# A change to a kernel

A Trainium2 kernel in Tile for eight cores. Each change is traced through the code before it is run; then its result is given, and at the end why.

## The inputs

From the reference program:

~~~python
kernel_name = 'mk_seq_postln_d1_jaxref_r8_7f47a7'
~~~

The reference program's inputs, by name, type and shape, before any split over the cores:

~~~text
L0_attn_x_BSE: bfloat16 [4, 1024, 128]
L0_attn_w_q: bfloat16 [128, 16, 64]
L0_attn_w_k: bfloat16 [128, 16, 64]
L0_attn_w_v: bfloat16 [128, 16, 64]
L0_attn_w_o: bfloat16 [128, 16, 64]
L0_ffn_W_exp: bfloat16 [128, 512]
L0_ffn_b_exp: bfloat16 [512]
L0_ffn_up_weights: bfloat16 [9, 256, 2, 2]
L0_ffn_up_bias: bfloat16 [512]
L0_ffn_down_weights: bfloat16 [9, 256, 2, 2]
L0_ffn_W_con: bfloat16 [512, 128]
L0_ffn_b_con: bfloat16 [128]
L0_ffn_down_bias: bfloat16 [128]
~~~

## The kernel

This version passes the check below.

~~~python
from contextlib import ExitStack
import concourse.bass as bass
from concourse import mybir
from concourse.libnrt import PhysicalAddress, get_dma_mask_from_physical, logical_to_physical_core_id
from concourse.masks import make_identity
BF = mybir.dt.bfloat16
F32 = mybir.dt.float32
I32 = mybir.dt.int32
ALU = mybir.AluOpType
ACT = mybir.ActivationFunctionType
AX = mybir.AxisListType
PSUM = bass.MemoryType.PSUM
EPS = 1e-5
EROOT = (0.03564453125, (128 * EPS) ** 0.5 - 0.03564453125)
RG = [list(range(8))]
def input_shard_spec():
    return {
        "L0_attn_x_BSE": (("core_a", "core_b"), None, None),
        "L0_attn_w_q": (None, "hbm", None),
        "L0_attn_w_k": (None, "hbm", None),
        "L0_attn_w_v": (None, "hbm", None),
        "L0_attn_w_o": (None, "hbm", None),
    }
def kernel(tc, ins, outs):
    nc = tc.nc
    out = outs[0]
    x = ins["L0_attn_x_BSE"]
    with ExitStack() as es:
        cst = es.enter_context(tc.tile_pool(name="cst", bufs=1))
        wrk = es.enter_context(tc.tile_pool(name="wrk", bufs=4))
        ptp = es.enter_context(tc.tile_pool(name="ptp", bufs=6))
        sps = es.enter_context(tc.tile_pool(name="sps", bufs=2, space=PSUM))
        ops = es.enter_context(tc.tile_pool(name="ops", bufs=2, space=PSUM))
        mps = es.enter_context(tc.tile_pool(name="mps", bufs=2, space=PSUM))
        def misc(name="misc", dt=F32):
            nmisc[0] += 1
            early = nmisc[0] <= 10 and nmisc[0] % 2 == 0
            return (ops if early else mps).tile([128, 512] if dt == F32 else [128, 1024], dt, name=name, tag="o" if early else "misc")
        nmisc = [0]
        ident = cst.tile([128, 128], BF, name="ident")
        make_identity(nc, ident[:])
        xk = cst.tile([128, 8, 128], BF, name="xk")
        wq = cst.tile([128, 512], BF, name="wq")
        wk = cst.tile([128, 512], BF, name="wk")
        wv = cst.tile([128, 512], BF, name="wv")
        wo = cst.tile([128, 512], BF, name="wo")
        def load_heads(eng, dst, key):
            eng.dma_start(out=dst[:], in_=ins[key][:, :, :].rearrange("e h k -> e (h k)"))
        nc.sync.dma_start(out=xk[:, 0:2, :], in_=x[0, 0:256, :].rearrange("(j p) d -> p j d", p=128))
        load_heads(nc.scalar, wk, "L0_attn_w_k")
        load_heads(nc.sync, wq, "L0_attn_w_q")
        load_heads(nc.scalar, wv, "L0_attn_w_v")
        nc.sync.dma_start(out=xk[:, 2:8, :], in_=x[0, 256:1024, :].rearrange("(j p) d -> p j d", p=128))
        load_heads(nc.sync, wo, "L0_attn_w_o")
        rank = nc.sync.partition_id()
        pid = nc.partition_id()
        par = pid % 2
        chunk = pid // 2
        other = chunk * 2 + (1 - par)
        nc.scalar.preload_act_table(ACT.Exp)
        wz = cst.tile([128, 128], BF, name="wz")
        nc.vector.memset(wz[:], 0.0)
        va = cst.tile([128, 8, 8, 65], BF, name="va")
        nc.gpsimd.memset(va[:, :, :, 64:65], 1.0)
        bw = [ins["L0_ffn_up_weights"], ins["L0_ffn_down_weights"]]
        wst = [cst.tile([128, 2, 2 ** s * 4], BF, name=f"wst{s}") for s in range(7)]
        for s in range(7):
            r = 2 ** s
            n = 64 // r
            for side in range(2):
                src = bw[side][s, bass.ds(chunk * 64, 64), :, :].rearrange("(n w) a b -> n (w a b)", w=r)
                nc.sync.dma_start(out=wst[s][:, side, :], in_=src.unsqueeze(1).to_broadcast([n, 2 * r, 4 * r]))
        w7 = cst.tile([128, 2, 2, 4], BF, name="w7")
        w8 = cst.tile([128, 2, 2, 4], BF, name="w8")
        for side in range(2):
            nc.sync.dma_start(out=w7[:, side, :, :], in_=bw[side][7, :, :, :].rearrange("(n p) a b -> p n (a b)", p=128))
            nc.sync.dma_start(out=w8[:, side, :, :], in_=bw[side][8, :, :, :].rearrange("(n p) a b -> p n (a b)", p=128))
        wexp = cst.tile([128, 128], BF, name="wexp")
        nc.sync.dma_start(out=wexp[:], in_=ins["L0_ffn_W_exp"][:, bass.ds(chunk * 128, 128)])
        wcon = cst.tile([128, 4, 128], BF, name="wcon")
        nc.sync.dma_start(out=wcon[:], in_=ins["L0_ffn_W_con"][:, :].rearrange("(c p) d -> p c d", p=128))
        bexp = cst.tile([128, 1], BF, name="bexp")
        upb = cst.tile([128, 4], BF, name="upb")
        brow = cst.tile([128, 129], BF, name="brow")
        nc.gpsimd.memset(brow[:], 0.0)
        nc.gpsimd.memset(brow[0:1, 128:129], EROOT[0])
        nc.gpsimd.memset(brow[32:33, 128:129], EROOT[1])
        with nc.allow_non_contiguous_dma(reason="small bias columns"):
            nc.sync.dma_start(out=bexp[:], in_=ins["L0_ffn_b_exp"][bass.ds(chunk * 128, 128)].rearrange("(p o) -> p o", o=1))
            nc.sync.dma_start(out=upb[:], in_=ins["L0_ffn_up_bias"][:].rearrange("(c p) -> p c", p=128))
        nc.sync.dma_start(out=brow[0:1, 0:128], in_=ins["L0_ffn_b_con"][:].rearrange("(o d) -> o d", o=1))
        nc.sync.dma_start(out=brow[1:2, 0:128], in_=ins["L0_ffn_down_bias"][:].rearrange("(o d) -> o d", o=1))
        cent = cst.tile([128, 128], BF, name="cent")
        nc.gpsimd.tensor_scalar(out=cent[:], in0=ident[:], scalar1=1.0, scalar2=-1.0 / 128, op0=ALU.mult, op1=ALU.add)
        hcent = cst.tile([128, 128], BF, name="hcent")
        nc.gpsimd.tensor_scalar(out=hcent[:], in0=ident[:], scalar1=0.5, scalar2=-1.0 / 256, op0=ALU.mult, op1=ALU.add)
        nhalf = cst.tile([128, 4], F32, name="nhalf")
        nc.gpsimd.memset(nhalf[:], -0.5)
        ones2 = cst.tile([128, 128], BF, name="ones2")
        nc.gpsimd.memset(ones2[:], 1.0)
        xT = cst.tile([128, 1024], BF, name="xT")
        qT = cst.tile([128, 4, 1024], BF, name="qT")
        kT = cst.tile([128, 4, 1024], BF, name="kT")
        def evac(eng, dst, src):
            if eng == "a":
                nc.scalar.copy(dst, src)
            else:
                nc.vector.tensor_copy(dst, src)
        def proj_x(t, eng):
            ps = misc("xtp", BF)
            for b in range(2):
                nc.tensor.transpose(ps[:, b * 128:(b + 1) * 128], xk[:, 2 * t + b, :], ident[:])
            evac(eng, xT[:, 256 * t:256 * t + 256], ps[:, 0:256])
        def proj_qk(t, w, dst, hp0, n, eng):
            ps = misc("qkp")
            for i in range(n):
                hp = hp0 + i
                nc.tensor.matmul(ps[:, i * 256:(i + 1) * 256], lhsT=w[:, hp * 128:(hp + 1) * 128], rhs=xT[:, 256 * t:256 * t + 256], start=True, stop=True)
            evac(eng, dst[:, hp0:hp0 + n, 256 * t:256 * t + 256], ps[:, 0:n * 256].rearrange("p (n q) -> p n q", n=n))
        def proj_v(j, eng):
            ps = misc("vp")
            nc.tensor.matmul(ps[:], lhsT=xT[:, j * 128:(j + 1) * 128], rhs=wv[:], start=True, stop=True)
            evac(eng, va[:, j, :, 0:64], ps[:].rearrange("p (h k) -> p h k", h=8))
        woT = cst.tile([128, 4, 128], BF, name="woT")
        def proj_wo():
            ps = misc("wop")
            for c in range(4):
                nc.tensor.matmul(ps[:, c * 128:(c + 1) * 128], lhsT=wo[:, c * 128:(c + 1) * 128], rhs=cent[:], start=True, stop=True)
            nc.vector.tensor_copy(woT[:].rearrange("p a b -> p (a b)"), ps[:])
        def projections(t):
            e = "v"
            return [
                lambda: proj_x(t, e),
                lambda: proj_qk(t, wq, qT, 0, 2, e),
                lambda: proj_qk(t, wk, kT, 0, 2, e),
                lambda: proj_v(2 * t, e),
                lambda: proj_v(2 * t + 1, e),
                lambda: proj_qk(t, wq, qT, 2, 2, e),
                lambda: proj_qk(t, wk, kT, 2, 2, e),
            ]
        class Unit:
            pass
        units = []
        for t in range(4):
            for hp in range(4):
                order = list(range(t))
                order.insert(0 if t == 1 and hp == 3 else min(t, 1), None)
                for k, jp in enumerate(order):
                    u = Unit()
                    u.t, u.hp, u.jp = t, hp, jp
                    u.diag = jp is None
                    u.first = k == 0
                    u.last = k == t
                    units.append(u)
        def s_mm(u):
            t, hp = u.t, u.hp
            ps = sps.tile([128, 2, 512], F32, name="s", tag="s")
            p = ptp.tile([128, 2, 512], BF, name="pt", tag="pt")
            def mm(dst, hh, j, q0, n):
                r0 = hh * 64
                nc.tensor.matmul(dst, lhsT=kT[r0:r0 + 64, hp, j * 128:(j + 1) * 128], rhs=qT[r0:r0 + 64, hp, q0:q0 + n], start=True, stop=True, skip_group_check=True)
            if u.diag:
                for hh in range(2):
                    mm(ps[:, hh, 0:256], hh, 2 * t, 256 * t, 256)
                for hh in range(2):
                    mm(ps[:, hh, 256:384], hh, 2 * t + 1, 256 * t + 128, 128)
                nc.scalar.activation(p[:, :, 0:384], ps[:, :, 0:384], ACT.Exp, scale=0.125)
                pm = p[:].rearrange("p h (b q) -> p h b q", q=128)[:, :, 0::2, :]
                nc.gpsimd.affine_select(out=pm, in_=pm, pattern=[[0, 2], [0, 2], [1, 128]], compare_op=ALU.is_ge, fill=0.0, base=0, channel_multiplier=-1)
            else:
                for b in range(2):
                    for hh in range(2):
                        mm(ps[:, hh, b * 256:(b + 1) * 256], hh, 2 * u.jp + b, 256 * t, 256)
                nc.scalar.activation(p[:], ps[:], ACT.Exp, scale=0.125)
            u.p = p
        rall = cst.tile([128, 4, 4, 2, 2], F32, name="rall")
        ot = [cst.tile([128, 4, 256], BF, name=f"ot{t}") for t in range(2)]
        obox = {}
        def av_mm(u):
            t, hp = u.t, u.hp
            if u.first:
                obox[(t, hp)] = ops.tile([128, 512], F32, name="o", tag="o")
            o = obox[(t, hp)][:, 0:260].rearrange("p (a b c) -> p a b c", a=2, b=2)
            blocks = []
            for hh in range(2):
                if u.diag:
                    blocks += [(0, hh, 2 * t, 0), (1, hh, 2 * t, 128), (1, hh, 2 * t + 1, 256)]
                else:
                    blocks += [(qt, hh, 2 * u.jp + b, b * 256 + qt * 128) for b in range(2) for qt in range(2)]
            for i, (qt, hh, j, c0) in enumerate(blocks):
                nc.tensor.matmul(o[:, qt, hh, :], lhsT=u.p[:, hh, c0:c0 + 128], rhs=va[:, j, 2 * hp + hh, :], start=(u.first and i == 0), stop=u.last, skip_group_check=True)
            if u.last:
                r = rall[:, t, hp, :, :]
                nc.vector.reciprocal(r, o[:, :, :, 64])
                on = wrk.tile([128, 2, 2, 64], BF, name="on", tag="on")
                nc.vector.tensor_tensor(out=on[:], in0=o[:, :, :, 0:64], in1=r.unsqueeze(3).to_broadcast([128, 2, 2, 64]), op=ALU.mult)
                u.on = on
        def o_transpose(*us):
            ps = misc("otp", BF)
            for i, u in enumerate(us):
                for qt in range(2):
                    nc.tensor.transpose(ps[:, i * 256 + qt * 128:i * 256 + (qt + 1) * 128], u.on[:, qt, :, :].rearrange("p h k -> p (h k)"), ident[:])
            t, hp, n = us[0].t, us[0].hp, len(us)
            nc.vector.tensor_copy(ot[t % 2][:, hp:hp + n, :].rearrange("p a b -> p (a b)"), ps[:, 0:n * 256])
        ysend = [cst.tile([128, 128], BF, name=f"ysend{t}") for t in range(4)]
        yrecv = [cst.tile([128, 8, 128], BF, name=f"yrecv{t}") for t in range(3)]
        ylast = cst.tile([128, 128], BF, name="ylast")
        fown = cst.tile([128, 2], BF, name="fown")
        nc.gpsimd.memset(fown[:], 0.0)
        flast = cst.tile([128, 8, 2], BF, name="flast")
        yown = [cst.tile([128, 128], F32, name=f"yown{t}") for t in range(4)]
        pre = [cst.tile([128, 129], F32, name=f"pre{t}") for t in range(4)]
        for t in range(4):
            nc.gpsimd.memset(pre[t][:, 128:129], (128 * EPS) ** 0.5)
        x1T = cst.tile([128, 512], BF, name="x1T")
        fsend = cst.tile([128, 512], BF, name="fsend")
        frecv = cst.tile([128, 8, 512], BF, name="frecv")
        fevery = cst.tile([128, 8, 512], BF, name="fevery")
        fcount = cst.tile([1, 1], I32, name="fcount")
        fm = cst.tile([128, 1], BF, name="fm")
        onec = cst.tile([128, 1], BF, name="onec")
        nc.gpsimd.memset(onec[:], 1.0)
        wsend = cst.tile([128, 260], BF, name="wsend")
        nc.gpsimd.memset(wsend[:], 0.0)
        wall = cst.tile([128, 8, 260], BF, name="wall")
        every = [cst.tile([128, 8, 128], BF, name=f"every{t}") for t in range(4)]
        for t in range(4):
            nc.vector.memset(every[t][:], 0.0)
        class Norm:
            def __init__(self, srcs):
                n = self.n = len(srcs)
                self.srcs = srcs
                self.st = wrk.tile([128, n, 6], F32, name="st", tag=f"st{n}")
                self.mv = wrk.tile([128, n, 2], F32, name="mv", tag=f"mv{n}")
                self.ve = wrk.tile([128, n], F32, name="ve", tag=f"ve{n}")
                self.rs = wrk.tile([128, n], F32, name="rs", tag=f"rs{n}")
            def stats(self, i):
                nc.vector.bn_stats(out=self.st[:, i, :], in_=self.srcs[i])
            def aggr(self, i):
                nc.vector.bn_aggr(out=self.mv[:, i, :], in_=self.st[:, i, :])
            def rstd(self):
                nc.vector.tensor_scalar_add(self.ve[:], self.mv[:, :, 1], EPS)
                nc.gpsimd.tensor_tensor(self.rs[:], self.ve[:], nhalf[:, 0:self.n], op=ALU.pow)
            def apply(self, i, dst):
                nc.vector.tensor_scalar(out=dst, in0=self.srcs[i], scalar1=self.mv[:, i, 0:1], scalar2=self.rs[:, i:i + 1], op0=ALU.subtract, op1=ALU.mult)
        class CNorm:
            def __init__(self, srcs):
                n = self.n = len(srcs)
                self.srcs = srcs
                self.sq = wrk.tile([128, n], F32, name="sq", tag=f"sq{n}")
                self.rs = wrk.tile([128, n], F32, name="rs", tag=f"rs{n}")
            def square(self, i, on_act):
                if on_act:
                    junk = wrk.tile([128, 129], BF, name="junk", tag="junka")
                    nc.scalar.activation(junk[:], self.srcs[i], ACT.Square, accum_out=self.sq[:, i:i + 1])
                else:
                    junk = wrk.tile([128, 129], BF, name="junk", tag="junkv")
                    nc.vector.scalar_tensor_tensor(out=junk[:], in0=self.srcs[i], scalar=1.0, in1=self.srcs[i], op0=ALU.mult, op1=ALU.mult, accum_out=self.sq[:, i:i + 1])
            def rstd(self):
                nc.gpsimd.tensor_tensor(self.rs[:], self.sq[:], nhalf[:, 0:self.n], op=ALU.pow)
            def apply(self, i, dst):
                nc.vector.tensor_scalar(out=dst, in0=self.srcs[i][:, 0:128], scalar1=self.rs[:, i:i + 1], scalar2=128 ** 0.5, op0=ALU.mult, op1=ALU.mult)
        def ln_stats(srcs):
            a = Norm(srcs)
            for i in range(a.n):
                a.stats(i)
            for i in range(a.n):
                a.aggr(i)
            a.rstd()
            return a
        def ln_apply(a, dsts):
            for i, d in enumerate(dsts):
                a.apply(i, d)
        with tc.collective(replica_groups=RG, shared_outs=[wall[:]] + [b[:] for b in yrecv[:3]] + [e[:] for e in every] + [frecv[:], fevery[:], ylast[:], flast[:]], sems=12) as cc:
            def bcast(dst, src, k):
                inc = cc.remote_dma_broadcast_einops(dst[:], src[:], remote_sem=cc.sems[k], repeat="R p f -> S p R f")
                cc.wait_inc(cc.sems[k], inc, acquire=[dst[:]])
            def route(arm, rank):
                phys = logical_to_physical_core_id(arm.logical - arm.logical % 8 + rank, arm.node_id_4)
                pa = PhysicalAddress.from_phys(phys, node_id=arm.node_id_4)
                return dict(pid=pa.pnc, routing_id=pa.rid, dma_engine_mask=get_dma_mask_from_physical(int(arm) % 128, phys))
            def arrivals(arm, ranks):
                me = int(arm) % 128
                base = arm.logical - arm.logical % 8
                return sum(get_dma_mask_from_physical(logical_to_physical_core_id(base + r, arm.node_id_4), me).bit_count() for r in ranks)
            def y_mm(y, t, hp):
                for qt in range(2):
                    yq = y[:, qt * 128:(qt + 1) * 128]
                    if hp is None:
                        lh = xT[:, 256 * t:256 * t + 256].rearrange("p (q two) -> p two q", two=2)[:, qt, :]
                        nc.tensor.matmul(yq, lhsT=lh, rhs=hcent[:], start=(qt == 0), stop=False, skip_group_check=True)
                    else:
                        lh = ot[t % 2][:, hp, :].rearrange("p (q two) -> p two q", two=2)[:, qt, :]
                        nc.tensor.matmul(yq, lhsT=lh, rhs=woT[:, hp, :], start=False, stop=(hp == 3), skip_group_check=True)
            def finish_t(t):
                y = misc("y")
                y_mm(y, t, None)
                for hp in range(4):
                    y_mm(y, t, hp)
                send_t(t, y)
                nc.vector.tensor_copy(yown[t][:], y[:, bass.ds(par * 128, 128)])
            def flags():
                rf = rall[:].rearrange("p t a b c -> p (t a b c)")
                g1 = wrk.tile([128, 64], F32, name="g1", tag="g1")
                g2 = wrk.tile([128, 64], F32, name="g2", tag="g2")
                nc.vector.tensor_scalar(out=g1[:], in0=rf, scalar1=1e-30, scalar2=None, op0=ALU.is_ge)
                nc.vector.scalar_tensor_tensor(out=g2[:], in0=rf, scalar=1e30, in1=g1[:], op0=ALU.is_le, op1=ALU.mult)
                nc.vector.tensor_reduce(out=fown[:, 0:1], in_=g2[:], axis=AX.X, op=ALU.min)
            def send_t(t, y):
                nc.vector.tensor_copy(ysend[t][:], y[:, bass.ds((1 - par) * 128, 128)])
                bcast(yrecv[t], ysend[t], t)
            def swap_last(y):
                nc.vector.tensor_copy(ysend[3][:], y[:, bass.ds((1 - par) * 128, 128)])
                nc.vector.tensor_copy(yown[3][:], y[:, bass.ds(par * 128, 128)])
                for arm in tc.SwitchCoreId([mybir.EngineType.Pool]):
                    peer = arm.logical % 8 ^ 1
                    cc.remote_dma(ylast[:], ysend[3][:], remote_sem=cc.sems[3], **route(arm, peer))
                    cc.wait_inc(cc.sems[3], arrivals(arm, [peer]), acquire=[ylast[:]])
                flags()
                bcast(flast, fown, 11)
            def recv_last():
                nc.vector.tensor_tensor(out=pre[3][:, 0:128], in0=yown[3][:], in1=ylast[:], op=ALU.add)
            def recv_t(t):
                nc.vector.tensor_tensor(out=pre[t][:, 0:128], in0=yown[t][:], in1=yrecv[t][:, bass.ds(other, 1), :].rearrange("p o d -> p (o d)"), op=ALU.add)
            def store(t, eng):
                ov = out[:, :, :].rearrange("b (t p two) d -> t p b (two d)", t=4, two=2)
                eng.dma_start(out=ov[t], in_=every[t][:].rearrange("p (b two) d -> p b (two d)", two=2))
            n1 = {}
            def norm1_stats():
                a = n1[0] = CNorm([pre[t][:] for t in range(3)])
                for t in range(3):
                    a.square(t, False)
                a.rstd()
            def count_flags():
                ps = misc("cnt")
                nc.tensor.matmul(ps[0:1, 0:1], lhsT=fm[:], rhs=onec[:], start=True, stop=True)
                nc.vector.tensor_copy(fcount[:], ps[0:1, 0:1])
            def exact_attention():
                qrow = cst.tile([128, 1], F32, name="qrow")
                krow = cst.tile([128, 1024], F32, name="krow")
                pen = cst.tile([128, 2, 1024], F32, name="pen")
                sf = cst.tile([128, 1024], F32, name="sf")
                pf = cst.tile([128, 1024], BF, name="pf")
                ptf = cst.tile([128, 8, 128], BF, name="ptf")
                qs = cst.tile([128, 256], BF, name="qs")
                ks = cst.tile([128, 1024], BF, name="ks")
                vs = cst.tile([128, 8, 2, 64], BF, name="vs")
                ws = cst.tile([128, 128], BF, name="ws")
                xs = cst.tile([128, 256], BF, name="xs")
                onf = cst.tile([128, 2, 64], BF, name="onf")
                otf = cst.tile([128, 128], BF, name="otf")
                yall = cst.tile([128, 4, 2, 128], F32, name="yall")
                sc = cst.tile([128, 4], F32, name="sc")
                ya = cst.tile([128, 4, 128], F32, name="ya")
                gf = cst.tile([128, 4, 512], BF, name="gf")
                gs = cst.tile([128, 5, 128], BF, name="gs")
                ofa = cst.tile([128, 512], BF, name="ofa")
                nc.gpsimd.iota(krow[:], pattern=[[1, 1024]], base=0, channel_multiplier=0, allow_small_or_imprecise_dtypes=True)
                nc.gpsimd.iota(qrow[:], pattern=[[0, 1]], base=0, channel_multiplier=2, allow_small_or_imprecise_dtypes=True)
                def rows(ap, qt):
                    return ap.rearrange("p (q two) -> p two q", two=2)[:, qt, :]
                for ti in range(4):
                    nc.vector.tensor_copy(xs[:], xT[:, bass.ds(ti * 256, 256)])
                    for qt in range(2):
                        y = misc("yf")
                        nc.tensor.matmul(y[:, 0:128], lhsT=rows(xs[:], qt), rhs=hcent[:], start=True, stop=True)
                        nc.vector.tensor_copy(yall[:, bass.ds(ti, 1), qt, :].rearrange("p o d -> p (o d)"), y[:, 0:128])
                        nc.vector.tensor_scalar(out=pen[:, qt, :], in0=krow[:], scalar1=qrow[:], scalar2=-3e38, op0=ALU.is_gt, op1=ALU.mult)
                        nc.vector.tensor_scalar(out=qrow[:], in0=qrow[:], scalar1=float(1 if qt == 0 else 255), scalar2=None, op0=ALU.add)
                    for hi in range(4):
                        nc.vector.tensor_copy(qs[:], qT[:, bass.ds(hi, 1), bass.ds(ti * 256, 256)].rearrange("p o q -> p (o q)"))
                        nc.vector.tensor_copy(ks[:], kT[:, bass.ds(hi, 1), :].rearrange("p o q -> p (o q)"))
                        nc.vector.tensor_copy(vs[:], va[:, :, bass.ds(hi * 2, 2), 0:64])
                        nc.vector.tensor_copy(ws[:], woT[:, bass.ds(hi, 1), :].rearrange("p o q -> p (o q)"))
                        for qt in range(2):
                            for hh in range(2):
                                r0 = hh * 64
                                ps = sps.tile([128, 2, 512], F32, name="s", tag="s")
                                for b in range(2):
                                    nc.tensor.matmul(ps[:, b, :], lhsT=rows(qs[r0:r0 + 64, :], qt), rhs=ks[r0:r0 + 64, b * 512:(b + 1) * 512], start=True, stop=True)
                                nc.vector.tensor_tensor(out=sf[:], in0=ps[:].rearrange("p a b -> p (a b)"), in1=pen[:, qt, :], op=ALU.add)
                                nc.vector.tensor_reduce(out=sc[:, 0:1], in_=sf[:], axis=AX.X, op=ALU.max)
                                nc.vector.tensor_scalar(out=sc[:, 1:2], in0=sc[:, 0:1], scalar1=-0.125, scalar2=None, op0=ALU.mult)
                                nc.scalar.activation(pf[:], sf[:], ACT.Exp, scale=0.125, bias=sc[:, 1:2], accum_out=sc[:, 2:3])
                                nc.vector.reciprocal(sc[:, 3:4], sc[:, 2:3])
                                pp = misc("ptp", BF)
                                for j in range(8):
                                    nc.tensor.transpose(pp[:, j * 128:(j + 1) * 128], pf[:, j * 128:(j + 1) * 128], ident[:])
                                nc.vector.tensor_copy(ptf[:].rearrange("p j q -> p (j q)"), pp[:])
                                po = misc("po")
                                for j in range(8):
                                    nc.tensor.matmul(po[:, 0:64], lhsT=ptf[:, j, :], rhs=vs[:, j, hh, :], start=(j == 0), stop=(j == 7))
                                nc.vector.tensor_scalar(out=onf[:, hh, :], in0=po[:, 0:64], scalar1=sc[:, 3:4], scalar2=None, op0=ALU.mult)
                            pt = misc("otf", BF)
                            nc.tensor.transpose(pt[:, 0:128], onf[:].rearrange("p h k -> p (h k)"), ident[:])
                            nc.vector.tensor_copy(otf[:], pt[:, 0:128])
                            y = misc("yf")
                            nc.tensor.matmul(y[:, 0:128], lhsT=otf[:], rhs=ws[:], start=True, stop=True)
                            yd = yall[:, bass.ds(ti, 1), qt, :].rearrange("p o d -> p (o d)")
                            nc.vector.tensor_tensor(out=yd, in0=y[:, 0:128], in1=yd, op=ALU.add)
                nc.vector.tensor_copy(fsend[:].rearrange("p (t d) -> p t d", t=4), yall[:, :, bass.ds(1 - par, 1), :].rearrange("p t o d -> p t (o d)"))
                bcast(frecv, fsend, 9)
                nc.vector.tensor_tensor(
                    out=ya[:],
                    in0=yall[:, :, bass.ds(par, 1), :].rearrange("p t o d -> p t (o d)"),
                    in1=frecv[:, bass.ds(other, 1), :].rearrange("p o (t d) -> p t (o d)", t=4),
                    op=ALU.add,
                )
                for ti in range(4):
                    src = ya[:, bass.ds(ti, 1), :].rearrange("p o d -> p (o d)")
                    x1b = wrk.tile([128, 128], BF, name="x1b", tag="x1b")
                    ln_apply(ln_stats([src]), [x1b[:]])
                    ps = misc("x1p", BF)
                    nc.tensor.transpose(ps[:, 0:128], x1b[:], ident[:])
                    nc.vector.tensor_copy(x1T[:, bass.ds(ti * 128, 128)], ps[:, 0:128])
                for b in range(4):
                    ps = misc("fup")
                    nc.tensor.matmul(ps[:], lhsT=wup[:, b * 128:(b + 1) * 128], rhs=x1T[:], start=True, stop=True)
                    nc.scalar.activation(gf[:, b, :], ps[:], ACT.Gelu, bias=bup[:, b:b + 1])
                for ti in range(4):
                    nc.vector.tensor_copy(gs[:, 0:4, :], gf[:, :, bass.ds(ti * 128, 128)])
                    nc.vector.tensor_copy(gs[:, 4, :], x1T[:, bass.ds(ti * 128, 128)])
                    z = misc("zf")[:, 0:128]
                    nc.tensor.matmul(z, lhsT=ones2[:], rhs=brow[:, 0:128], start=True, stop=False)
                    nc.tensor.matmul(z, lhsT=gs[:, 4, :], rhs=cent[:], start=False, stop=False)
                    for b in range(4):
                        nc.tensor.matmul(z, lhsT=gs[:, b, :], rhs=wall[:, 2 * b, 130:258], start=False, stop=(b == 3))
                    ln_apply(ln_stats([z]), [ofa[:, bass.ds(ti * 128, 128)]])
                bcast(fevery, ofa, 10)
                for t in range(4):
                    nc.vector.tensor_copy(every[t][:], fevery[:, :, t * 128:(t + 1) * 128])
                    store(t, nc.gpsimd)
            def norm1_apply(a):
                x1 = wrk.tile([128, a.n, 128], BF, name="x1b", tag=f"x1b{a.n}")
                for i in range(a.n):
                    a.apply(i, x1[:, i, :])
                a.x1 = x1
            def norm1_tr(a, t):
                ps = misc("x1p", BF)
                for i in range(a.n):
                    nc.tensor.transpose(ps[:, i * 128:(i + 1) * 128], a.x1[:, i, :], ident[:])
                nc.vector.tensor_copy(x1T[:, t * 128:(t + a.n) * 128], ps[:, 0:a.n * 128])
            kk = cst.tile([128, 2, 2, 2, 2, 2], F32, name="kk")
            prep = {}
            def ffn_prep_pool():
                eng = nc.gpsimd
                m1 = cst.tile([128, 7], F32, name="m1")
                m0 = cst.tile([128, 7], F32, name="m0")
                idx = cst.tile([128, 7], I32, name="idx")
                bit = cst.tile([128, 7], I32, name="bit")
                eng.iota(idx[:], pattern=[[0, 7]], base=0, channel_multiplier=1)
                for s in range(7):
                    eng.memset(bit[:, s:s + 1], 2 ** s)
                nc.vector.tensor_tensor(out=bit[:], in0=idx[:], in1=bit[:], op=ALU.bitwise_and)
                nc.vector.tensor_scalar(out=m1[:], in0=bit[:], scalar1=1, scalar2=None, op0=ALU.is_ge)
                nc.vector.tensor_scalar(out=m0[:], in0=bit[:], scalar1=1, scalar2=None, op0=ALU.is_lt)
                yield
                tcur = None
                for s in range(7):
                    r = 2 ** s
                    w4 = wst[s][:].rearrange("p a (w o i) -> p a o w i", o=2, i=2)
                    sel = cst.tile([128, 2, 2, r], F32, name=f"sel{s}")
                    sel1 = cst.tile([128, 2, 2, r], F32, name=f"selb{s}")
                    eng.tensor_tensor(sel[:], w4[:, :, :, :, 0], m0[:, s:s + 1].unsqueeze(2).unsqueeze(3).to_broadcast([128, 2, 2, r]), op=ALU.mult)
                    if s > 4:
                        yield
                    eng.tensor_tensor(sel1[:], w4[:, :, :, :, 1], m1[:, s:s + 1].unsqueeze(2).unsqueeze(3).to_broadcast([128, 2, 2, r]), op=ALU.mult)
                    if s > 2:
                        yield
                    eng.tensor_tensor(sel[:], sel[:], sel1[:], op=ALU.add)
                    if s > 5:
                        yield
                    if tcur is None:
                        tcur = sel[:].rearrange("p a o w -> p a (o w)")
                    else:
                        tn = cst.tile([128, 2, 2, r], BF if s == 6 else F32, name=f"tn{s}")
                        for o in range(2):
                            eng.tensor_tensor(tn[:, :, o, :], tcur, sel[:, :, o, :], op=ALU.mult)
                        tcur = tn[:].rearrange("p a o w -> p a (o w)")
                    yield
                prep["M"] = tcur
            wet = cst.tile([128, 129], BF, name="wet")
            kc = cst.tile([128, 4], F32, name="kc")
            xa = cst.tile([128, 128], F32, name="xa")
            xb = cst.tile([128, 128], BF, name="xb")
            xc = cst.tile([128, 128], F32, name="xc")
            mT = cst.tile([128, 128], BF, name="mT")
            wmean = cst.tile([128, 1], F32, name="wmean")
            bmean = cst.tile([128, 1], F32, name="bmean")
            def center_bias():
                nc.vector.tensor_reduce(out=bmean[:], in_=brow[:, 0:128], axis=AX.X, op=ALU.add)
                nc.vector.tensor_scalar(out=bmean[:], in0=bmean[:], scalar1=1.0 / 128, scalar2=None, op0=ALU.mult)
                nc.vector.tensor_scalar(out=brow[:, 0:128], in0=brow[:, 0:128], scalar1=bmean[:], scalar2=None, op0=ALU.subtract)
            def ffn_kk():
                for side in range(2):
                    for o8 in range(2):
                        a7 = w7[:, side, :, :].rearrange("p i8 (o7 i7) -> p o7 i8 i7", o7=2)
                        a8 = w8[:, side, :, o8 * 2:o8 * 2 + 2].unsqueeze(3).to_broadcast([128, 2, 2, 2])
                        nc.gpsimd.tensor_tensor(kk[:, side, o8, :, :, :], a7, a8, op=ALU.mult)
                kv = kk[:].rearrange("p a b c d e -> p a (b c) (d e)")
                nc.gpsimd.tensor_copy(kc[:].unsqueeze(2), kv[:, 1, :, bass.ds(chunk, 1)])
            def ffn_wet():
                ps = misc("wet", BF)
                nc.tensor.transpose(ps[:, 0:128], wexp[:], ident[:])
                nc.vector.tensor_copy(wet[:, 0:128], ps[:, 0:128])
                nc.vector.tensor_copy(wet[:, 128:129], bexp[:])
            def ffn_x(co):
                if co == 0:
                    nc.gpsimd.tensor_tensor(xa[:], wcon[:, 0, :], kc[:, 0:1].to_broadcast([128, 128]), op=ALU.mult)
                else:
                    dst = xb if co == 3 else xa
                    nc.gpsimd.tensor_tensor(xc[:], wcon[:, co, :], kc[:, co:co + 1].to_broadcast([128, 128]), op=ALU.mult)
                    nc.gpsimd.tensor_tensor(dst[:], xa[:], xc[:], op=ALU.add)
            def ffn_mT():
                ps = misc("mTp", BF)
                nc.tensor.transpose(ps[:, 0:128], prep["M"][:, 1, :], ident[:])
                nc.vector.tensor_copy(mT[:], ps[:, 0:128])
            def ffn_prep_send():
                ps = misc("yp")
                nc.tensor.matmul(ps[:, 0:129], lhsT=prep["M"][:, 0, :], rhs=wet[:], start=True, stop=True, skip_group_check=True)
                nc.tensor.matmul(ps[:, 130:258], lhsT=mT[:], rhs=xb[:], start=True, stop=True, skip_group_check=True)
                nc.vector.tensor_copy(wsend[:, 0:129], ps[:, 0:129])
                nc.vector.tensor_reduce(out=wmean[:], in_=ps[:, 130:258], axis=AX.X, op=ALU.add)
                nc.vector.tensor_scalar(out=wmean[:], in0=wmean[:], scalar1=1.0 / 128, scalar2=None, op0=ALU.mult)
                nc.vector.tensor_scalar(out=wsend[:, 130:258], in0=ps[:, 130:258], scalar1=wmean[:], scalar2=None, op0=ALU.subtract)
                bcast(wall, wsend, 4)
            wup = cst.tile([128, 512], BF, name="wup")
            bup = cst.tile([128, 4], F32, name="bup")
            bupb = cst.tile([128, 4], BF, name="bupb")
            dg = cst.tile([128, 16, 128], BF, name="dg")
            def ffn_prep_dg(co):
                kv = kk[:].rearrange("p a b c d e -> p a (b c) (d e)")
                for ci in range(4):
                    nc.vector.tensor_scalar(out=dg[:, co * 4 + ci, :], in0=ident[:], scalar1=kv[:, 0, co, ci:ci + 1], scalar2=None, op0=ALU.mult)
            def ffn_prep_all():
                kv = kk[:].rearrange("p a b c d e -> p a (b c) (d e)")
                wpair = wall[:].rearrange("p (c two) f -> p c two f", two=2)[:, :, 0, :]
                ps = misc("wupp")
                for co in range(4):
                    for ci in range(4):
                        nc.tensor.matmul(ps[:, co * 128:(co + 1) * 128], lhsT=wall[:, 2 * ci, 0:128], rhs=dg[:, co * 4 + ci, :], start=(ci == 0), stop=(ci == 3))
                nc.vector.tensor_copy(wup[:], ps[:])
                tb = cst.tile([128, 4, 4], F32, name="tb")
                nc.vector.tensor_tensor(out=tb[:], in0=kv[:, 0, :, :], in1=wpair[:, :, 128].unsqueeze(1).to_broadcast([128, 4, 4]), op=ALU.mult)
                tb2 = cst.tile([128, 4], F32, name="tb2")
                nc.vector.reduce_sum(out=tb2[:], in_=tb[:], axis=AX.X)
                nc.vector.tensor_tensor(out=bup[:], in0=tb2[:], in1=upb[:], op=ALU.add)
                nc.vector.tensor_copy(bupb[:], bup[:])
            def up_bias(b0, n, ps):
                w = bupb[:, b0:b0 + n].unsqueeze(2).to_broadcast([128, n, ps.shape[-1] // n])
                nc.tensor.matmul(ps, lhsT=ident[:], rhs=w, start=True, stop=False, skip_group_check=True)
            def up(b, ps, x1, first):
                nc.tensor.matmul(ps, lhsT=wup[:, b * 128:(b + 1) * 128], rhs=x1, start=first, stop=True, skip_group_check=True)
            def down(z, g, t):
                nc.tensor.matmul(z, lhsT=ones2[:], rhs=brow[:], start=True, stop=False, skip_group_check=True)
                z = z[:, 0:128]
                nc.tensor.matmul(z, lhsT=x1T[:, t * 128:(t + 1) * 128], rhs=cent[:], start=False, stop=False, skip_group_check=True)
                for b in range(4):
                    nc.tensor.matmul(z, lhsT=g[:, b * 128:(b + 1) * 128], rhs=wall[:, 2 * b, 130:258], start=False, stop=(b == 3), skip_group_check=True)
            def ship(ts):
                for arm in tc.SwitchCoreId([mybir.EngineType.Pool]):
                    r = arm.logical % 8
                    for t in ts:
                        if r:
                            cc.remote_dma(every[t][:, r, :], every[t][:, 0, :], remote_sem=cc.sems[5 + t], **route(arm, 0))
                        else:
                            cc.wait_inc(cc.sems[5 + t], arrivals(arm, range(1, 8)), acquire=[every[t][:, 1:8, :]])
            events = {}
            def later(step, *fs):
                events.setdefault(step, []).extend(fs)
            def warm(n):
                for _ in range(n):
                    nc.tensor.matmul(wps[:, 0, 0:128], lhsT=wz[:], rhs=wz[:], start=True, stop=True, skip_group_check=True)
            LAG = 3
            ENG = {mybir.EngineType.PE, mybir.EngineType.Activation, mybir.EngineType.DVE, mybir.EngineType.Pool}
            with tc.manual_schedule(engines=ENG):
                gen = ffn_prep_pool()
                done = []
                wps = sps.tile([128, 2, 512], F32, name="s", tag="s")
                A, V = "a", "v"
                warm(14)
                proj_x(0, V)
                warm(4)
                proj_qk(0, wk, kT, 0, 1, V)
                proj_qk(0, wq, qT, 0, 1, A)
                proj_qk(0, wq, qT, 1, 1, A)
                proj_qk(0, wk, kT, 1, 1, V)
                later(0, lambda: proj_qk(0, wq, qT, 2, 2, A), lambda: proj_qk(0, wk, kT, 2, 2, V))
                later(1, lambda: proj_x(1, V), lambda: proj_v(0, V))
                later(2, lambda: proj_v(1, A))
                later(3, lambda: proj_qk(1, wq, qT, 0, 2, A), lambda: proj_qk(1, wk, kT, 0, 2, V))
                later(4, lambda: proj_v(2, V))
                later(5, lambda: proj_v(3, A))
                later(6, lambda: proj_qk(1, wq, qT, 2, 2, V))
                later(7, lambda: proj_qk(1, wk, kT, 2, 2, A))
                later(8, lambda: proj_x(2, V))
                later(9, lambda: proj_qk(2, wq, qT, 0, 2, A))
                later(10, lambda: proj_qk(2, wk, kT, 0, 2, V))
                later(11, proj_wo)
                later(12, lambda: proj_v(4, A))
                later(13, lambda: proj_v(5, V))
                later(14, lambda: finish_t(0))
                later(15, lambda: proj_qk(2, wq, qT, 2, 2, V))
                later(16, lambda: proj_qk(2, wk, kT, 2, 2, V))
                later(19, lambda: proj_x(3, V))
                later(20, lambda: proj_qk(3, wq, qT, 0, 2, V))
                later(21, lambda: finish_t(1))
                later(22, lambda: proj_qk(3, wk, kT, 0, 2, V))
                later(24, lambda: proj_v(6, V))
                later(26, lambda: proj_v(7, V))
                later(28, lambda: proj_qk(3, wq, qT, 2, 2, V))
                later(29, lambda: proj_qk(3, wk, kT, 2, 2, V))
                later(30, lambda: finish_t(2))
                later(34, lambda: [recv_t(t) for t in range(3)], norm1_stats)
                later(36, lambda: norm1_apply(n1[0]))
                later(39, lambda: norm1_tr(n1[0], 0))
                for k in range(24):
                    later(k, lambda: next(gen, None))
                later(16, ffn_kk)
                later(23, ffn_wet)
                for co in range(4):
                    later(19 + co, lambda co=co: ffn_x(co))
                later(25, ffn_mT)
                later(27, ffn_prep_send)
                for co in range(4):
                    later(30 + co, lambda co=co: ffn_prep_dg(co))
                later(33, center_bias)
                later(34, ffn_prep_all)
                for i in range(len(units)):
                    s_mm(units[i])
                    if i >= LAG:
                        av_mm(units[i - LAG])
                    for f in events.pop(i, []):
                        f()
                    if i >= LAG + 2 and units[i - LAG - 2].last:
                        done.append(units[i - LAG - 2])
                        if done[-1].t == 3 or len(done) == 2:
                            o_transpose(*done)
                            done.clear()
                assert not events, sorted(events)
                gt = [cst.tile([128, 512], BF, name=f"gt{t}") for t in range(4)]
                n = len(units)
                def up_t(t, ps):
                    for b in range(4):
                        up(b, ps[:, b * 128:(b + 1) * 128], x1T[:, t * 128:(t + 1) * 128], False)
                def gelu(g, ps):
                    nc.scalar.activation(g, ps, ACT.Gelu)
                av_mm(units[n - 3])
                o_transpose(units[n - 5])
                av_mm(units[n - 2])
                nc.scalar.preload_act_table(ACT.Gelu)
                y = misc("y")
                y_mm(y, 3, None)
                for hp in range(2):
                    y_mm(y, 3, hp)
                s1 = sps.tile([128, 2, 512], F32, name="s", tag="s")
                av_mm(units[n - 1])
                s2 = sps.tile([128, 2, 512], F32, name="s", tag="s")
                y_mm(y, 3, 2)
                up_bias(0, 4, s1[:, 0, :])
                up_t(0, s1[:, 0, :])
                gelu(gt[0][:], s1[:, 0, :])
                o_transpose(units[n - 1])
                up_bias(0, 4, s2[:, 0, :])
                y_mm(y, 3, 3)
                swap_last(y)
                up_t(1, s2[:, 0, :])
                gelu(gt[1][:], s2[:, 0, :])
                up_bias(0, 4, s1[:, 1, :])
                up_t(2, s1[:, 1, :])
                gelu(gt[2][:], s1[:, 1, :])
                zs = []
                for t in range(2):
                    zs.append(ops.tile([128, 512], F32, name="z", tag="o")[:, 0:129])
                    down(zs[t], gt[t], t)
                zs.append(misc("z")[:, 0:129])
                down(zs[2], gt[2], 2)
                a2 = CNorm(zs[0:2])
                a2.square(0, True)
                a2.square(1, True)
                a22 = CNorm(zs[2:3])
                a22.square(0, True)
                recv_last()
                a1 = CNorm([pre[3][:]])
                a1.square(0, False)
                a1.rstd()
                a2.rstd()
                a22.rstd()
                s3 = sps.tile([128, 2, 512], F32, name="s", tag="s")
                for h in range(2):
                    up_bias(2 * h, 2, s3[:, h, 0:256])
                wps = sps.tile([128, 2, 512], F32, name="s", tag="s")
                warm(10)
                norm1_apply(a1)
                norm1_tr(a1, 3)
                for b in range(4):
                    up(b, s3[:, b // 2, b % 2 * 128:(b % 2 + 1) * 128], x1T[:, 384:512], False)
                for h in range(2):
                    gelu(gt[3][:, h * 256:(h + 1) * 256], s3[:, h, 0:256])
                for t in range(2):
                    a2.apply(t, every[t][:, 0, :])
                a22.apply(0, every[2][:, 0, :])
                ship(range(3))
                nc.vector.tensor_reduce(out=fm[:], in_=flast[:, :, 0], axis=AX.X, op=ALU.min)
                z3 = ops.tile([128, 512], F32, name="z", tag="o")
                down(z3[:, 0:129], gt[3], 3)
                count_flags()
                a3 = CNorm([z3[:, 0:129]])
                a3.square(0, True)
                a3.rstd()
                a3.apply(0, every[3][:, 0, :])
                ship([3])
            with tc.If(rank == 0):
                for t in range(4):
                    store(t, nc.sync)
            okv = nc.values_load(fcount[0:1, 0:1], engines=ENG, min_val=0, max_val=128)
            with tc.If(okv < 128, preferred_fallthrough_block=False):
                exact_attention()
~~~

## The check

Each version is built for the chip and then run in the instruction-level simulator with its race detector on. The run must end, and the outputs must be finite and agree with the reference within bounds. A version can fail by a data race, a semaphore race, a deadlock, NaN or inf, wrong values, a read of memory that it has not written, or a refusal by the build. The simulator fills memory that was never written with NaN and refuses most reads of bytes that still belong to an earlier tile. Tile gives a tile its slot at its first write; tiles of one tag take their slots in the order in which the code first writes them, while other ready work may be reordered; a deadlock over slots is found when the kernel is built. The race detector takes semaphore waits and drains, with what follows from them, as order. Queue order serves between TensorE's matmuls and transposes, except in the row-tile case below; on another engine it does not order a compute instruction's write after an earlier compute instruction's read, whatever the distance. It also counts as data races, when nothing orders them, two engines on one PSUM bank and 32-partition quadrant, reads included; two matmuls from different row tiles of one tiling mode into one bank and quadrant; and two Pool instructions in which different Q7 cores both read or both write the same 16 partitions, the cores being counted from each operand's start partition. A wait on an engine's compute instruction covers its earlier compute instructions. Most reads of SBUF or PSUM bytes last written under another tensor's name are refused, padding included.

## Change 1, to the kernel above

~~~diff
--- before.py
+++ after.py
@@ -196,7 +196,7 @@
                 nc.vector.tensor_tensor(out=on[:], in0=o[:, :, :, 0:64], in1=r.unsqueeze(3).to_broadcast([128, 2, 2, 64]), op=ALU.mult)
                 u.on = on
         def o_transpose(*us):
-            ps = misc("otp", BF)
+            ps = misc("otp", BF) if us[0].t == 0 else obox[(us[0].t, us[0].hp)][:, 260:388].bitcast(BF)
             for i, u in enumerate(us):
                 for qt in range(2):
                     nc.tensor.transpose(ps[:, i * 256 + qt * 128:i * 256 + (qt + 1) * 128], u.on[:, qt, :, :].rearrange("p h k -> p (h k)"), ident[:])
@@ -627,14 +627,18 @@
                 later(33, center_bias)
                 later(34, ffn_prep_all)
                 for i in range(len(units)):
-                    s_mm(units[i])
+                    if not 4 <= i < 24:
+                        s_mm(units[i])
+                    elif i % 2 == 0:
+                        s_mm(units[i])
+                        s_mm(units[i + 1])
                     if i >= LAG:
                         av_mm(units[i - LAG])
                     for f in events.pop(i, []):
                         f()
                     if i >= LAG + 2 and units[i - LAG - 2].last:
                         done.append(units[i - LAG - 2])
-                        if done[-1].t == 3 or len(done) == 2:
+                        if done[-1].t > 0 or len(done) == 2:
                             o_transpose(*done)
                             done.clear()
                 assert not events, sorted(events)
~~~

### Trace

1. The hunks, in order.
 - `o_transpose`: for t > 0 the PSUM target moves from a `misc` tile (tag "misc", `mps`) to columns 260:388 of the unit's own "o" tile (`ops`, 2 slots), viewed as bf16.
 - Loop: for i in 4..23 the score matmuls are issued in pairs at even i. This touches `sps` (2 slots), `ptp` (6 slots), and reads of `qT`/`kT`.
 - `done` test: t = 1 and t = 2 now transpose one unit at a time, as t = 3 already did.

2. Shape of the new target. The "o" tile is [128, 512] fp32, one 2 KiB bank. Columns 260:388 are bytes 1040..1552, and as bf16 they give 256 elements. Attention output occupies 0:260, so there is no overlap. The slice with i = 0 and qt = 0, 1 covers 0:128 and 128:256. The copy reads `ps[:, 0:n * 256]`, which needs n = 1. Units with t > 0 arrive singly under `done[-1].t > 0`. The four t = 0 units leave as two pairs at steps 6 and 8, so no pair mixes t. Both transposes write all 256 elements before the copy, under the same tile's name.

3. Does a transpose in the accumulator's bank damage the sum? The Trainium skill's PSUM page says a 2-byte transpose clears the bank's written bits and overwrites its own words; data elsewhere stays. It runs after the last `av_mm`, and its input `u.on` comes from the VectorE multiply that follows the reciprocal. Both reads of `o` are therefore finished, so cleared bits hurt no later accumulation and no VectorE read meets the write. Unit step, even runs and a 4-byte start keep every pair in an aligned word. The next tenant opens with `start=(u.first and i == 0)`, which clears the bits again.

4. Does the longer life of "o" tiles jam two slots? Unit k is accumulated at step k+3 and transposed at k+5, after that step's `av_mm`.
 - t = 1: hp0 (units 4, 5) starts at step 7 and transposes at 10; hp1 (6, 7) starts at 9; hp2 (unit 8) starts at 11, after hp0's transpose is issued.
 - t = 2: hp0 ends with unit 14, transposed at 19; hp1 starts at 18, hp2 at 21.
 - Tail: unit 35 transposes after `av_mm(units[n - 3])`; unit 39 transposes before the two "z" tiles are written.
 At most two are live at once. The copy that frees a slot waits on nothing newer, so no cycle forms.

5. Do paired scores read `qT`/`kT` before they are written? Even step i now issues unit i+1 ahead of step i's events.
 - Step 4, units 4, 5 (t1 hp0, diagonal second): query and key from step 3.
 - Step 8, units 8, 9 (hp2): query at 6, key at 7.
 - Step 10, units 10, 11 (hp3, diagonal first): the same two events.
 - Step 12, units 12, 13 (t2 hp0): query at 9, key at 10.
 - Step 18, units 18, 19 (hp2): 15 and 16.
 - Step 22, units 22, 23 (hp3): the same.
 - Step 24, unit 24 alone: 20 and 22.
 Every source precedes its reader, and no unit is skipped or repeated.

6. Slots for the pairs. At even i, unit i+1's score tile needs the exp of i-1, already issued at step i-2 ahead of later ScalarE evacuations. For `pt`, units i-3..i+1 are live, five of six; unit i+1 takes the slot of unit i-5, consumed at step i-2. Score banks remain one per `hh`, so row tiles 0 and 64 never share a bank.

7. Other order effects. `misc` calls one to ten precede any transpose, so the early alternation is unaltered. `ot[1]` for t = 1 is complete at step 16, before `finish_t(1)` at 21, and t = 3 rewrites it from step 32. `ot[0]` for t = 2 starts at 19, after `finish_t(0)` at 14, and is complete at 28, before 30. The four "on" buffers live no longer than before.

8. Weighing. No ordering, slot or value fault emerges. The riskiest access is the transpose into the live accumulator bank; it is closed by `u.on` depending on the last read of `o`. What remains is how the builder treats a bitcast slice or a transpose in a bank whose group closed with `stop=u.last`; nothing printed refuses either. The forecast is a pass.

Verdict before the run: it passes the check (chance of passing: 84 in 100).

### Result

The version passed the check.

## Why change 1 passed

A near version deadlocked:

~~~text
concourse.bass_interp.DeadlockException: Deadlock detected!
Tile o_429 (needed by I-430, InstMatmult from kernel.py::191) is waiting for a slot of tag 'o' (without tag= or offset=, a tile's tag is its name) of pool 'ops' (bufs=2); all of that tag's slots are held by o_371, o_412.
If the tiles on a line above must be live at the same time, raise bufs= for their tag or give some of them another tag.
Core 0, ins I-431, InstMatmult from kernel.py::191 deadlocked waiting for instruction I-430, InstMatmult from kernel.py::191 to start in instruction I-431
[cut]
~~~

From that version to this one:

~~~diff
--- before.py
+++ after.py
@@ -196,9 +196,11 @@
                 nc.vector.tensor_tensor(out=on[:], in0=o[:, :, :, 0:64], in1=r.unsqueeze(3).to_broadcast([128, 2, 2, 64]), op=ALU.mult)
                 u.on = on
-        def o_transpose(u):
-            ps = obox[(u.t, u.hp)][:, 260:388].bitcast(BF)
-            for qt in range(2):
-                nc.tensor.transpose(ps[:, qt * 128:(qt + 1) * 128], u.on[:, qt, :, :].rearrange("p h k -> p (h k)"), ident[:])
-            nc.vector.tensor_copy(ot[u.t % 2][:, u.hp, :], ps)
+        def o_transpose(*us):
+            ps = misc("otp", BF) if us[0].t == 0 else obox[(us[0].t, us[0].hp)][:, 260:388].bitcast(BF)
+            for i, u in enumerate(us):
+                for qt in range(2):
+                    nc.tensor.transpose(ps[:, i * 256 + qt * 128:i * 256 + (qt + 1) * 128], u.on[:, qt, :, :].rearrange("p h k -> p (h k)"), ident[:])
+            t, hp, n = us[0].t, us[0].hp, len(us)
+            nc.vector.tensor_copy(ot[t % 2][:, hp:hp + n, :].rearrange("p a b -> p (a b)"), ps[:, 0:n * 256])
         ysend = [cst.tile([128, 128], BF, name=f"ysend{t}") for t in range(4)]
         yrecv = [cst.tile([128, 8, 128], BF, name=f"yrecv{t}") for t in range(3)]
@@ -574,4 +576,5 @@
             with tc.manual_schedule(engines=ENG):
                 gen = ffn_prep_pool()
+                done = []
                 wps = sps.tile([128, 2, 512], F32, name="s", tag="s")
                 A, V = "a", "v"
@@ -635,5 +638,8 @@
                         f()
                     if i >= LAG + 2 and units[i - LAG - 2].last:
-                        o_transpose(units[i - LAG - 2])
+                        done.append(units[i - LAG - 2])
+                        if done[-1].t > 0 or len(done) == 2:
+                            o_transpose(*done)
+                            done.clear()
                 assert not events, sorted(events)
                 gt = [cst.tile([128, 512], BF, name=f"gt{t}") for t in range(4)]
~~~

The change could most easily break at the two slots of tag "o". A transpose target inside the accumulator tile keeps that slot until `o_transpose` and its copy are done, two steps after the unit's last `av_mm`.

For t = 0 each head pair is a single unit, so a new "o" tile is first written at every step: units 0, 1 and 2 at steps 3, 4 and 5. In the near version every unit used `obox[(u.t, u.hp)][:, 260:388]`. Unit 0's transpose comes at step 5, but after that step's `av_mm` of unit 2. On the manually ordered TensorE, unit 2's first matmul therefore waits for a slot that only a later TensorE instruction can free. The message fits: `o_429` waits, and both slots are held by `o_371` and `o_412`. These are likely units 2, 0 and 1; the message does not name units.

The passing line is `ps = misc("otp", BF) if us[0].t == 0 else ...`. A t = 0 tile is then released after the reciprocal and multiply, which need no later TensorE work. For t = 1 first writes are two steps apart and for t = 2 three: head pair 0 of t = 1 is transposed at step 10, before head pair 2's first write at step 11. The rule of slot order comes from the check's description and the message.

On a chip. No chip run of this version is shown, and a pass in the simulator leaves that open.

The trace in hindsight. Step 4 decided it: it asks the right question and its counts for t = 1, t = 2 and the tail hold. It omits t = 0, the very case in which the near version deadlocked, so the `us[0].t == 0` branch is never credited.

Step 4's "transposed at k+5" is not general: units 0 and 2 wait for their pair and go at steps 6 and 8, k+6. Step 6's "already issued at step i-2" fails at i = 4: unit 3 is issued at step 3. Step 7's "precede any transpose" is false: calls 1 and 8 serve `proj_x` transposes; they do precede every `o_transpose`. Step 3's "next tenant" line does not hold for the last two t = 3 tiles: their slots go to "z" tiles, whose first matmul in `down` has `start=True`, so the bits are cleared there too.

The pass settles step 8's doubt: the builder accepts the bitcast slice and the transpose in that bank.

To carry over. When a transpose target moves into spare columns of an accumulator tile, count the tile's slots to the end of the transpose's copy, separately for the stretch where a new tile starts at every step.
